# A change to a kernel

A Trainium2 kernel in raw Bass. Each change is traced through the code before it is run; then its result is given, and at the end why.

## The inputs

From the reference program:

~~~python
kernel_name = 'mk_metaformer_d1_conv_nchw128_r2_7d71d3'
_drawn_inputs = setup_inputs
def setup_inputs(seed: int=0):
    np.random.seed(seed)
    _w = jnp.asarray
    def _rec_inputs():
        import jax
        import jax.numpy as jnp
        _gk = jax.random.key(seed)
        x = 7.22e-05 + 1 * jax.random.normal(jax.random.fold_in(_gk, 1), (16, 64, 32, 32), jnp.float32)
        return x
    x = _rec_inputs()
    def _L0_conv_setup():
        import jax, jax.numpy as jnp
        import numpy as np
        from jax import lax
        def _conv2d_nchw(x, w, pad_h):
            return lax.conv_general_dilated(x, w, window_strides=(1, 1), padding=((pad_h, pad_h), (0, 0)), dimension_numbers=('NCHW', 'OIHW', 'NCHW'))
        key = jax.random.key(seed)
        ks = jax.random.split(key, 7)
        B, C, S, W = (16, 64, 32, 32)
        NH = 64
        return {'image': jax.random.normal(ks[0], (B, C, S, W), dtype=jnp.float32), 'w_itos': jax.random.normal(ks[1], (4 * NH, C, 3, 1), dtype=jnp.float32) * 0.05, 'b_itos': jax.random.normal(ks[2], (4 * NH,), dtype=jnp.float32) * 0.05, 'w_stos': jax.random.normal(ks[3], (4 * NH, NH, 3, 1), dtype=jnp.float32) * 0.05, 'b_stos': jax.random.normal(ks[4], (4 * NH,), dtype=jnp.float32) * 0.05, 'h0': jax.random.normal(ks[5], (NH, W, 1), dtype=jnp.float32), 'c0': jax.random.normal(ks[6], (NH, W, 1), dtype=jnp.float32)}
    _L0_conv_all = _L0_conv_setup()
    _L0_conv_in = {k: v for k, v in _L0_conv_all.items() if k in ('w_itos', 'b_itos', 'w_stos', 'b_stos', 'h0', 'c0')}
    del _L0_conv_all
    def _L0_ffn_setup():
        import jax, jax.numpy as jnp
        import numpy as np
        B, S, D, E, H, O, K = (256, 1024, 64, 32, 256, 64, 8)
        key = jax.random.key(seed)
        k0, k1, k2, k3 = jax.random.split(key, 4)
        x = jax.random.normal(k0, (B, S, D), dtype=jnp.float32)
        gate_w = jax.random.normal(k1, (E, D), dtype=jnp.float32) * (1.0 / np.sqrt(D))
        gate_b = jnp.zeros((E,), dtype=jnp.float32)
        weight1 = jax.random.uniform(k2, (E, D + 1, H), dtype=jnp.float32, minval=-1.0, maxval=1.0) * (1.0 / np.sqrt(D + 1))
        weight2 = jax.random.uniform(k3, (E, H + 1, O), dtype=jnp.float32, minval=-1.0, maxval=1.0) * (1.0 / np.sqrt(H + 1))
        return {'x': x, 'gate_w': gate_w, 'gate_b': gate_b, 'weight1': weight1, 'weight2': weight2}
    _L0_ffn_all = _L0_ffn_setup()
    _L0_ffn_in = {k: v for k, v in _L0_ffn_all.items() if k in ('gate_w', 'gate_b', 'weight1', 'weight2')}
    del _L0_ffn_all
    return {'x': x, 'L0_conv_w_itos': _L0_conv_in['w_itos'], 'L0_conv_b_itos': _L0_conv_in['b_itos'], 'L0_conv_w_stos': _L0_conv_in['w_stos'], 'L0_conv_b_stos': _L0_conv_in['b_stos'], 'L0_conv_h0': _L0_conv_in['h0'], 'L0_conv_c0': _L0_conv_in['c0'], 'L0_ffn_gate_w': _L0_ffn_in['gate_w'], 'L0_ffn_gate_b': _L0_ffn_in['gate_b'], 'L0_ffn_weight1': _L0_ffn_in['weight1'], 'L0_ffn_weight2': _L0_ffn_in['weight2']}
def setup_inputs(seed=0):
    import zlib
    import numpy as np
    out = dict(_drawn_inputs(seed))
    spreads = {'L0_ffn_gate_b': (0.0, 0.1)}
    factors = {'L0_conv_b_stos': 3.137,
     'L0_ffn_gate_w': 8.0,
     'L0_ffn_weight1': 8.0,
     'L0_ffn_weight2': 8.0}
    for name, (base, spread) in spreads.items():
        noise = np.random.default_rng([zlib.crc32(name.encode()), seed]).standard_normal(out[name].shape)
        drawn = base * np.exp(spread * noise) if base else spread * noise
        out[name] = jnp.asarray(drawn.astype(out[name].dtype))
    for name, factor in factors.items():
        out[name] = (out[name] * factor).astype(out[name].dtype)
    return out
~~~

## The kernel

This version passes the check below. Parts that the changes do not touch are left out, as marked.

~~~python
from contextlib import ExitStack
import concourse.bass as bass
from concourse import mybir
F32 = mybir.dt.float32
F16 = mybir.dt.float16
ACT = mybir.ActivationFunctionType
ALU = mybir.AluOpType
AX = mybir.AxisListType
B, C, S, W = 16, 64, 32, 32
E, K, H = 32, 8, 256
NB = B // 2
COLS = NB * W
RT = 4
TOK = RT * W
NT = S // RT
NG = NB // 2
QUAD = 4
GATES = 4 * C
GATE_ORDER = (3, 2, 0, 1)
PAD = W + 2
W_STACKS = ((0, 0, 0), (0, 1, 1), (1, 0, 0), (1, 1, 1), (1, 2, 2), (0, 0, 1), (1, 0, 1))
X_PARTS, H_PARTS, X_PAIR, H_PAIR = (0, 1), (2, 3, 4), 5, 6
EPS_CONV, EPS_FFN = 1e-6, 1e-5
DMA = 16
BN = 6
X_LOADS = ((0, 1), (1, 2), (2, 4), (4, 8))
AHEAD = 4
class Tile:
    def __init__(self, n, half, par):
        self.n, self.half, self.par = n, half, par
    def shift(self, d):
        p = self.par + d
        return Tile(self.n + d, self.half + p // 2, p % 2)
def known(v):
    return isinstance(v, int)
def wait(eng, sem, value):
    if not known(value) or value > 0:
        eng.wait_ge(sem, value)
def metaformer(nc, x, w_itos, b_itos, w_stos, b_stos, h0, c0, gate_w, gate_b, w1, w2, out, scratch0, scratch1):
    ctx = ExitStack()
    with ctx:
        def sb(name, shape, dt=F32):
            return ctx.enter_context(nc.sbuf_tensor(name, shape, dt))
        def sem(name):
            return ctx.enter_context(nc.semaphore(name))
# ... lines 46 to 61 left out
        b2 = sb("b2", [C, E])
        xc = sb("xc", [128, NB, NT, TOK])
        st0 = sb("st0", [128, B, BN])
        v0 = sb("v0", [128, 4, B])
# ... lines 66 to 85 left out
        x1t = sb("x1t", [128, 2, NB, TOK])
        xtok = sb("xtok", [128, NT, B, C])
        st1 = sb("st1", [128, B, BN])
        v1 = sb("v1", [128, 4, B])
        r1 = sb("r1", [128, B])
        r1t = sb("r1t", [B, TOK])
        rfs = sb("rfs", [128, NT, B])
        rbf = sb("rbf", [128, NG, TOK])
        lgr = sb("lgr", [128, NG, TOK])
        lg = sb("lg", [128, NG, NT, TOK])
        top = sb("top", [128, NG, K])
        top_e = sb("top_e", [128, NG, K])
# ... lines 98 to 105 left out
        tail_room = x_stks[:, :, :, :, :].rearrange("p a b c k -> p (a b c k)").bitcast(F32)
        unpicked = [tail_room[:, NT * TOK * p:NT * TOK * p + NT * TOK] for p in range(2)]
        y = tail_room[:, 2 * NT * TOK:].rearrange("p (a k) -> p a k", a=2)
        hid = xtok[:, 0:2, :, :].rearrange("p a b c -> p (a b c)").rearrange("p (q h) -> p q h", h=H)
        hid_t = rb_xr[:, :, :].rearrange("p a (q k j) -> p (a q) k j", k=2, j=128)
# ... lines 111 to 115 left out
        psum = [ctx.enter_context(nc.psum_tensor(f"ps{i}", [128, 512], F32)) for i in range(8)]
# ... lines 117 to 119 left out
        PICK_BANKS = psum[4:6] + psum[0:2]
        HID_BANKS = psum[0:2] + psum[4:6]
        HT_BANKS = psum[2:4] + psum[6:8]
        Y_BANKS = psum[4:8]
# ... lines 124 to 132 left out
        s_lgr = sem("s_lgr")
# ... lines 134 to 148 left out
        s_r0c = sem("s_r0c")
        s_scr0 = sem("s_scr0")
        s_rb = sem("s_rb")
        s_xr = sem("s_xr")
# ... lines 153 to 178 left out
        s_lg = sem("s_lg")
        s_lgm = sem("s_lgm")
# ... lines 181 to 205 left out
        NSTK = 10
        def half(h):
            return slice(C * h, C * h + C)
        def hi_rows(h):
            return slice(C * h, C * h + C)
        def lo_rows(h):
            return slice(C * (1 - h), C * (1 - h) + C)
        block = ctx.enter_context(nc.Block())
        @block.sync
        def _(q):
            def store_r0(n):
                q.wait_ge(s_r0c, n + 1)
                if n:
                    q.wait_ge(s_scr0, DMA * n)
                q.dma_start(scratch0[n], r0t[:, n % 2, :]).then_inc(s_scr0, DMA)
            def spread_r0(t):
                if known(t.n):
                    q.wait_ge(s_scr0, DMA * (t.n + 1))
                for h in range(2):
                    q.dma_start(rb[half(h), :, :],
                                scratch0[bass.ds(t.n, 1)].rearrange("n (b h) t -> h (n b) t", h=2)[h]
                                .partition_broadcast(C)) \
                        .then_inc(s_rb, DMA)
            def stack_x(t):
                q.wait_ge(s_xlo, t.n + 1)
                if not (known(t.n) and t.n < 1):
                    q.wait_ge(s_conv, RT * t.n - 3)
                for h in range(2):
                    parts, pair, below = x_parts[t.par][h], x_pair[t.par][h], x_pair[1 - t.par][h]
                    q.dma_start(parts[0:C, :, :], x_hi[half(h), :, :]).then_inc(s_stk, DMA)
                    q.dma_start(parts[C:2 * C, :, :], x_lo[half(h), :, :]).then_inc(s_stk, DMA)
                    q.dma_start(pair[0:C, 1:RT, :], x_hi[half(h), 0:RT - 1, :]).then_inc(s_stk, DMA)
                    q.dma_start(pair[C:2 * C, :, :], x_hi[half(h), :, :]).then_inc(s_stk, DMA)
                    q.dma_start(below[0:C, 0:1, :], x_hi[half(h), RT - 1:RT, :]).then_inc(s_stk, DMA)
            def spread_r1(t):
                q.wait_ge(s_r1c, t.n + 1)
                q.dma_start(scratch1[:, :], r1t[:, :]).then_inc(s_scr1, DMA)
                q.wait_ge(s_scr1, DMA * (t.n + 1))
                r_g = scratch1.rearrange("(g q) t -> q g t", q=QUAD)
                for k in range(QUAD):
                    q.dma_start(rbf[E * k:E * k + E, :, :], r_g[k].partition_broadcast(E)).then_inc(s_rbf, DMA)
            def keep_x1(t):
                q.wait_ge(s_x1, RT * (t.n + 1))
                q.dma_start(xc[:, :, bass.ds(t.n, 1), :], x1t[:, t.par, :, :].unsqueeze(2)).then_inc(s_x1f, DMA)
            def phase(t, first=False, last=False):
                if not last:
                    spread_r0(t.shift(1))
                if first:
                    for n in range(AHEAD, AHEAD + 2):
                        store_r0(n)
                if not first:
                    keep_x1(t.shift(-1))
                if not last:
                    stack_x(t.shift(1))
                if first:
                    for n in range(AHEAD + 2, NT):
                        store_r0(n)
                if not first:
                    spread_r1(t.shift(-1))
            t0, t7 = Tile(0, 0, 0), Tile(NT - 1, (NT - 1) // 2, 1)
            def load_x(k):
                a, b = X_LOADS[k]
                for h in range(2):
                    q.dma_start(xc[half(h), :, a:b, :], x_cm[h, :, :, a * TOK:b * TOK]
                                .rearrange("c b (n t) -> c b n t", t=TOK)).then_inc(s_x[k], DMA)
            load_x(0)
            for a in range(2):
                for n, w in enumerate((w_itos, w_stos)):
                    q.dma_start(w_rows[:, a, n, :], w[128 * a:128 * a + 128].rearrange("o c k one -> o (c k one)")) \
                        .then_inc(s_wld, DMA)
            load_x(1)
            for h in range(2):
# ... lines 278 to 283 left out
                    q.dma_start(b_rows[:, n, half(h)], b.rearrange("(g c) -> g c", c=C)).then_inc(s_wld2, DMA)
            load_x(2)
            q.wait_ge(s_zero, 1)
            for h in range(2):
                q.dma_start(gw_rows[E * h:E * h + E, C * h:C * h + C], gate_w).then_inc(s_wld2, DMA)
            for k in range(QUAD):
                q.dma_start(gbias[E * k:E * k + E, :], gate_b.unsqueeze(1)).then_inc(s_wld2, DMA)
            q.dma_start(b2_rows[:, :], w2[:, H, :]).then_inc(s_wld2, DMA)
            store_r0(0)
            spread_r0(t0)
            load_x(3)
            for n in range(1, AHEAD - 1):
                store_r0(n)
            stack_x(t0)
            for n in range(AHEAD - 1, AHEAD):
                store_r0(n)
            phase(t0, first=True)
            q.dma_start(w1s[:, :, :], w1.rearrange("e k h -> k e h")).then_inc(s_w12, DMA)
            for k in range(2):
                q.dma_start(w2s[:, k, :, :], w2[:, 128 * k:128 * k + 128, :].rearrange("e k o -> k e o")) \
                    .then_inc(s_w12, DMA)
            q.wait_ge(s_scr0, DMA * NT)
            with q.Fori(0, (NT - 2) // 2) as k:
                t = Tile(2 * k + 1, k, 1)
                phase(t)
                phase(t.shift(1))
            phase(t7, last=True)
            keep_x1(t7)
            spread_r1(t7)
            for b in range(NB):
                q.wait_ge(s_ye, 2 * b + 2)
                for h in range(2):
                    q.dma_start(out_cm[h, :, b, :], y[half(h), b % 2, :]).then_inc(s_out[b % 2], DMA)
            for p in range(2):
                q.wait_ge(s_out[p], DMA * NB)
        @block.gpsimd
        def _(p):
            p.memset(gw_rows[:, :], 0.0).then_inc(s_zero, 1)
            p.memset(ident[:, :], 0.0).then_inc(s_const, 1)
            p.wait_ge(s_const, 1)
            p.affine_select(out=ident[:, :], in_=ident[:, :], compare_op=ALU.not_equal, fill=1.0,
                            base=0, pattern=[[-1, 128]], channel_multiplier=1).then_inc(s_const, 1)
            p.memset(pow_exp[:, :], -0.5).then_inc(s_const, 1)
# ... lines 327 to 334 left out
            def rsqrt0(n):
                p.wait_ge(s_fin0, 5 * (n + 1))
                wait(p, s_r0t, n)
                p.tensor_tensor(r0[:, :], v0[:, 1, :], pow_exp[:, :], ALU.pow).then_inc(s_r0, 1)
            def rsqrt1(t):
                p.wait_ge(s_fin1, 5 * (t.n + 1))
                p.tensor_tensor(r1[:, :], v1[:, 1, :], pow_exp[:, :], ALU.pow).then_inc(s_r1, 1)
            def residual(t, i):
                n = RT * t.n + i
                p.wait_ge(s_h32, n + 1)
                rows = slice(W * i, W * i + W)
                p.tensor_tensor(x1t[:, t.par, :, rows].unsqueeze(2), xc[:, :, bass.ds(t.n, 1), rows],
                                h32[:, i % 2, :].rearrange("p (b w) -> p b w", w=W).unsqueeze(2), ALU.add) \
                    .then_inc(s_x1, 1)
            def scale_logits(t):
                p.wait_ge(s_lgr, t.n + 1)
                p.wait_ge(s_rbf, QUAD * DMA * (t.n + 1))
                p.tensor_tensor(lg[:, :, bass.ds(t.n, 1), :], lgr[:, :, :].unsqueeze(2), rbf[:, :, :].unsqueeze(2),
                                ALU.mult).then_inc(s_lgm, 1)
            def scale_rows(t, before, skip):
                p.wait_ge(s_rb, 2 * DMA * (t.n + 1))
                wait(p, s_xlo, t.n)
                order = "p b n (s w) -> p (n s) b w"
                p.tensor_tensor(xr[:, :, :, :], xc[:, :, skip:, :][:, :, bass.ds(before, 1), :].rearrange(order, w=W),
                                rb[:, :, :].rearrange("p b (s w) -> p s b w", w=W), ALU.mult).then_inc(s_xr, 1)
            def phase(t, first=False, last=False):
                for i in range(RT):
                    residual(t, i)
                    if i == 0 and not last:
                        scale_rows(t.shift(1), t.n, 1)
                    if first and AHEAD + i < NT:
                        rsqrt0(AHEAD + i)
                    if i == 1 and not first:
                        rsqrt1(t.shift(-1))
                if not first:
                    p.wait_ge(s_x1f, DMA * t.n)
                    scale_logits(t.shift(-1))
            t0, t7 = Tile(0, 0, 0), Tile(NT - 1, (NT - 1) // 2, 1)
            rsqrt0(0)
            p.wait_ge(s_wt, len(W_STACKS))
            p.memset(pool_t[:, :, :], 0.0).then_inc(s_const2, 1)
            p.wait_ge(s_const2, 1)
            p.memset(pool_t[C:C + 1, :, :], 1.0).then_inc(s_const2, 1)
            p.wait_ge(s_const2, 2)
            scale_rows(t0, 0, 0)
            for n in range(1, AHEAD):
                rsqrt0(n)
            phase(t0, first=True)
            with p.Fori(0, (NT - 2) // 2) as k:
                t = Tile(2 * k + 1, k, 1)
                phase(t)
                phase(t.shift(1))
            phase(t7, last=True)
            rsqrt1(t7)
            scale_logits(t7)
        @block.scalar
        def _(a):
            def row_scale_parts(t):
                a.wait_ge(s_xr, t.n + 1)
                wait(a, s_stk, DMA * NSTK * t.n)
                a.activation(x_hi[:, :, :], xr[:, :, :, :].rearrange("p s b w -> p s (b w)"), ACT.Copy) \
                    .then_inc(s_xhi, 1)
            def hi_part(n, slot, par):
                for h in range(2):
                    a.activation(h_stk[par][h][hi_rows(h), :, 1:W + 1],
                                 h32[half(h), slot, :].rearrange("p (b w) -> p b w", w=W), ACT.Copy) \
                        .then_inc(s_hhi, 1)
            def step(t, i):
                n, par = RT * t.n + i, i % 2
                a.wait_ge(s_gof, n + 1)
                wait(a, s_h32, n)
                a.activation(sg_o[:, :], ps_of[par][:, 0:COLS], ACT.Sigmoid, bias=bias[:, 3:4]).then_inc(s_so, 1)
                wait(a, s_cell, n)
                a.activation(sg_f[:, :], ps_of[par][:, COLS:2 * COLS], ACT.Sigmoid, bias=bias[:, 2:3]) \
                    .then_inc(s_sf, 1)
                a.wait_ge(s_h32, n + 1)
                hi_part(n, par, 1 - par)
                a.wait_ge(s_gig, n + 1)
                a.activation(sg_i[:, :], ps_ig[par][:, 0:COLS], ACT.Sigmoid, bias=bias[:, 0:1]).then_inc(s_ig, 1)
                a.activation(th_g[:, :], ps_ig[par][:, COLS:2 * COLS], ACT.Tanh, bias=bias[:, 1:2]) \
                    .then_inc(s_ig, 1)
            def keep_tokens(t):
                for k in range(2):
                    a.wait_ge(s_ft, 2 * t.n + k + 1)
                    a.activation(xtok[:, bass.ds(t.n, 1), 8 * k:8 * k + 8, :].rearrange("p t b c -> p t (b c)"),
                                 ps_t[k][:, :].unsqueeze(1), ACT.Copy).then_inc(s_xtok, 1)
            def keep_logits(t):
                a.wait_ge(s_lg, t.n + 1)
                a.activation(lgr[:, :, :].rearrange("p g t -> p (g t)"), ps_lg[:, :], ACT.Copy).then_inc(s_lgr, 1)
            def phase(t, first=False, last=False):
                step(t, 0)
                if not first:
                    keep_tokens(t.shift(-1))
                step(t, 1)
                if not last:
                    row_scale_parts(t.shift(1))
                step(t, 2)
                if not first:
                    keep_logits(t.shift(-1))
                step(t, 3)
            for n in range(len(W_STACKS)):
                a.wait_ge(s_wt, min(n // 2 * 2 + 2, len(W_STACKS)))
                a.activation(w_hi[:, n, :], psum[n // 2][:, GATES * (n % 2):GATES * (n % 2) + GATES], ACT.Copy) \
                    .then_inc(s_whi, 1)
            a.wait_ge(s_init, 4 * DMA)
            a.wait_ge(s_const, 11)
            hi_part(-1, 1, 0)
            t0, t7 = Tile(0, 0, 0), Tile(NT - 1, (NT - 1) // 2, 1)
            row_scale_parts(t0)
            a.wait_ge(s_wbias, 1)
            phase(t0, first=True)
            with a.Fori(0, (NT - 2) // 2) as k:
                t = Tile(2 * k + 1, k, 1)
                phase(t)
                phase(t.shift(1))
            phase(t7, last=True)
            keep_tokens(t7)
            a.wait_ge(s_lgm, NT - 1)
            keep_logits(t7)
            for g in range(NG):
                a.wait_ge(s_sub, 2 * g + 2)
                tokens = lg[:, g, :, :].rearrange("p t k -> p (t k)")
                a.activation(tokens, tokens, ACT.Exp, bias=gb_sub[:, g:g + 1], accum_out=esum[:, g:g + 1]) \
                    .then_inc(s_exp, 1)
                a.activation(top_e[:, g, :], top[:, g, :], ACT.Exp, bias=gb_sub[:, g:g + 1]).then_inc(s_exp, 1)
            a.wait_ge(s_po, 1)
            a.wait_ge(s_const2, 2)
            a.activation(pool_t[0:C, :, 0:B], psum[3][0:C, :].rearrange("p (i e) -> p e i", e=E), ACT.Copy) \
                .then_inc(s_pot, 1)
            for k in range(4):
# ... lines 465 to 468 left out
        def _(v):
            def variances(t, st, var, s_bn, count, s_fin, eps):
                v.wait_ge(s_bn, count)
                v.tensor_tensor(var[:, 0, :], st[:, :, 1], st[:, :, 4], ALU.subtract).then_inc(s_fin, 1)
                v.tensor_scalar(var[:, 1, :], st[:, :, 2], 1.0 / C, eps, ALU.mult, ALU.add).then_inc(s_fin, 1)
                v.wait_ge(s_fin, 5 * t.n + 2)
                v.scalar_tensor_tensor(var[:, 2, :], var[:, 0, :], 0.25, var[:, 0, :], ALU.mult, ALU.mult) \
                    .then_inc(s_fin, 1)
                v.scalar_tensor_tensor(var[:, 3, :], st[:, :, 5], 1.0 / C, var[:, 1, :], ALU.mult, ALU.add) \
                    .then_inc(s_fin, 1)
                v.wait_ge(s_fin, 5 * t.n + 4)
                v.tensor_tensor(var[:, 1, :], var[:, 2, :], var[:, 3, :], ALU.add).then_inc(s_fin, 1)
            def stats0(n):
                t = Tile(n, n // 2, n % 2)
                wait(v, s_r0, n)
                for k in range(2):
                    v.wait_ge(s_p0t, 2 * t.n + k + 1)
                    for b in range(8):
                        ins = v.bn_stats(st0[:, 8 * k + b, :], ps_t[k][:, C * b:C * b + C])
                    ins.then_inc(s_bn0, 1)
                variances(t, st0, v0, s_bn0, 2 * t.n + 2, s_fin0, EPS_CONV)
            def keep_r0t(n):
                v.wait_ge(s_r0t, n + 1)
                wait(v, s_scr0, DMA * (n - 1))
                v.tensor_copy(r0t[:, n % 2, :], ps_r[0:B, 0:TOK]).then_inc(s_r0c, 1)
            def lo_rows_of_x(t):
                v.wait_ge(s_xhi, t.n + 1)
                wait(v, s_stk, DMA * NSTK * t.n)
                v.tensor_tensor(x_lo[:, :, :], xr[:, :, :, :].rearrange("p s b w -> p s (b w)"), x_hi[:, :, :],
                                ALU.subtract).then_inc(s_xlo, 1)
            def lo_part(n, slot, par):
                for h in range(2):
                    v.wait_ge(s_hhi, 2 * (n + 1) + h + 1)
                    v.tensor_tensor(h_stk[par][h][lo_rows(h), :, 1:W + 1],
                                    h32[half(h), slot, :].rearrange("p (b w) -> p b w", w=W),
                                    h_stk[par][h][hi_rows(h), :, 1:W + 1], ALU.subtract).then_inc(s_hlo, 1)
                for h in range(2):
                    hi = h_stk[par][h][hi_rows(h), :, 1:W + 1]
                    v.tensor_copy(h_pair[par][h][0:C, :, 1:W + 1], hi).then_inc(s_hpair, 1)
                    v.tensor_copy(h_pair[par][h][C:2 * C, :, 0:W], hi).then_inc(s_hpair, 1)
            def step(t, i):
                n, par = RT * t.n + i, i % 2
                v.wait_ge(s_so, n + 1)
                wait(v, s_cell, n)
                if not (known(t.n) and n < 2):
                    v.wait_ge(s_x1, n - 1)
                v.tensor_tensor(h32[:, par, :], cell[:, par, :], sg_o[:, :], ALU.mult).then_inc(s_h32, 1)
                lo_part(n, par, 1 - par)
                v.wait_ge(s_sf, n + 1)
                v.tensor_tensor(fc[:, :], sg_f[:, :], cell[:, par, :], ALU.mult).then_inc(s_prod, 1)
                v.wait_ge(s_ig, 2 * n + 2)
                v.tensor_tensor(ig[:, :], sg_i[:, :], th_g[:, :], ALU.mult).then_inc(s_prod, 1)
                v.wait_ge(s_prod, 2 * n + 2)
                v.tensor_tensor(cell[:, 1 - par, :], fc[:, :], ig[:, :], ALU.add).then_inc(s_cell, 1)
            def stats1(t):
                v.wait_ge(s_xtok, 2 * t.n + 2)
                for b in range(B):
                    ins = v.bn_stats(st1[:, b, :], xtok[:, bass.ds(t.n, 1), b, :].rearrange("p t c -> p (t c)"))
                ins.then_inc(s_bn1, 1)
                variances(t, st1, v1, s_bn1, t.n + 1, s_fin1, EPS_FFN)
            def keep_r1(t):
                v.wait_ge(s_r1, t.n + 1)
                v.tensor_copy(rfs[:, bass.ds(t.n, 1), :], r1[:, :].unsqueeze(1)).then_inc(s_rfs, 1)
                v.wait_ge(s_r1t, t.n + 1)
                v.tensor_copy(r1t[:, :], ps_r[0:B, 0:TOK]).then_inc(s_r1c, 1)
            def phase(t, first=False, last=False):
                for i in range(RT):
                    step(t, i)
                    if first and AHEAD + i < NT:
                        stats0(AHEAD + i)
                    if first:
                        keep_r0t(AHEAD + i - 1)
                    if i == 0 and not first:
                        stats1(t.shift(-1))
                    if i == 1 and not last:
                        lo_rows_of_x(t.shift(1))
                    if i == 2 and not first:
                        keep_r1(t.shift(-1))
                if first:
                    keep_r0t(NT - 1)
            t0, t7 = Tile(0, 0, 0), Tile(NT - 1, (NT - 1) // 2, 1)
            for k in range(QUAD):
                for h in range(2):
                    v.memset(mask[E * k:E * k + E, h:h + 1], float(k % 2 == h)).then_inc(s_mask, 1)
            stats0(0)
            v.wait_ge(s_wld, 4 * DMA)
            for m in range(2):
                v.tensor_reduce(w_mean[:, m, :], w_rows[:, m, 0, :].rearrange("p (c k) -> p k c", k=3)[:, 0:2, :],
                                AX.X, ALU.add).then_inc(s_wstep, 1)
            v.wait_ge(s_wstep, 2)
            v.tensor_scalar(w_mean[:, :, :], w_mean[:, :, :], 1.0 / C, None, ALU.mult).then_inc(s_wstep, 1)
            v.wait_ge(s_wstep, 3)
            for n, (src, *taps) in enumerate(W_STACKS):
                for m in range(2):
                    for d, tap in enumerate(taps):
                        rows = w_rows[:, m, src, tap:3 * C:3]
                        dst = w_stack[:, m, n, C * d:C * d + C]
                        if src == 0:
                            v.tensor_scalar(dst, rows, w_mean[:, m, tap:tap + 1], None, ALU.subtract) \
                                .then_inc(s_wstep, 1)
                        else:
                            v.tensor_copy(dst, rows).then_inc(s_wstep, 1)
            for n in range(len(W_STACKS)):
# ... lines 572 to 580 left out
            v.wait_ge(s_gws, 2)
            v.tensor_scalar(gw_mean[:, :], gw_mean[:, :], 1.0 / C, None, ALU.mult).then_inc(s_gws, 1)
            v.wait_ge(s_gws, 3)
            for h in range(2):
                blk = gw_rows[E * h:E * h + E, C * h:C * h + C]
                v.tensor_scalar(blk, blk, gw_mean[E * h:E * h + E, :], None, ALU.subtract).then_inc(s_gws, 1)
            v.wait_ge(s_gwt, 1)
            v.tensor_copy(bias[:, :], ps_lg[:, 448:452]).then_inc(s_wbias, 1)
            v.tensor_copy(gw[:, :], ps_lg[:, 256:256 + 2 * E]).then_inc(s_gwc, 1)
            v.tensor_copy(b2[:, :], ps_lg[0:C, 384:384 + E]).then_inc(s_gwc, 1)
            v.wait_ge(s_init, 4 * DMA)
            lo_part(-1, 1, 0)
            keep_r0t(1)
            stats0(3)
            keep_r0t(2)
            lo_rows_of_x(t0)
            phase(t0, first=True)
            with v.Fori(0, (NT - 2) // 2) as k:
                t = Tile(2 * k + 1, k, 1)
                phase(t)
                phase(t.shift(1))
            phase(t7, last=True)
            stats1(t7)
            keep_r1(t7)
            def tokens(g):
                return lg[:, g, :, :].rearrange("p t k -> p (t k)")
            def best(g):
                v.max(top[:, g, :], tokens(g)).then_inc(s_top, 1)
                v.wait_ge(s_top, g + 1)
                v.tensor_tensor(gb_max[:, g:g + 1], top[:, g, 0:1], gbias[:, :], ALU.add).then_inc(s_sub, 1)
                v.wait_ge(s_sub, 2 * g + 1)
                v.tensor_tensor(gb_sub[:, g:g + 1], gbias[:, :], gb_max[:, g:g + 1], ALU.subtract).then_inc(s_sub, 1)
            def pick(g):
                v.wait_ge(s_exp, 2 * g + 2)
                wait(v, s_pick, g - 1)
                v.match_replace(unpicked[g % 2], top_e[:, g, :], tokens(g), 0.0).then_inc(s_unp, 1)
                v.reciprocal(rsum[:, g:g + 1], esum[:, g:g + 1]).then_inc(s_rsum, 1)
                v.wait_ge(s_unp, g + 1)
                v.tensor_tensor(tokens(g), tokens(g), unpicked[g % 2], ALU.subtract).then_inc(s_pick, 1)
            def keep_picks(g):
                wait(v, s_pool, g - 1)
                for k in range(2):
                    v.wait_ge(s_pt, 2 * g + k + 1)
                    scale = rfs[:, 4 * k:4 * k + 4, QUAD * g:QUAD * g + QUAD].unsqueeze(3) \
                        .to_broadcast([128, 4, QUAD, E])
                    v.tensor_tensor(pick_t[:, g % 2, 4 * k:4 * k + 4, :].rearrange("p t (q e) -> p t q e", e=E),
                                    PICK_BANKS[2 * (g % 2) + k][:, :].rearrange("p (t q e) -> p t q e", q=QUAD, e=E),
                                    scale, ALU.mult).then_inc(s_ptm, 1)
            v.wait_ge(s_lgm, NT)
            v.wait_ge(s_x1f, DMA * NT)
            best(0)
            best(1)
# ... lines 633 to 667 left out
            for n in range(2 * NB):
                b, k = n // 2, n % 2
                v.wait_ge(s_y, n + 1)
                if b >= 2 and k == 0:
                    v.wait_ge(s_out[b % 2], 2 * DMA * (b // 2))
                v.tensor_tensor(y[:, b % 2, 512 * k:512 * k + 512], Y_BANKS[n % 4][:, :],
                                xc[:, b, 4 * k:4 * k + 4, :].rearrange("p t k -> p (t k)"), ALU.add).then_inc(s_ye, 1)
        @block.tensor
        def _(pe):
            def turn(out_, in_, rows):
                return pe.transpose(out_, in_, ident[0:rows, 0:rows])
            def conv_rows(t, i):
                n, par = RT * t.n + i, i % 2
                if i == 0:
                    pe.wait_ge(s_stk, DMA * NSTK * (t.n + 1))
                if not (known(t.n) and n < 2):
                    pe.wait_ge(s_ig, 2 * (n - 1))
                for gate in range(4):
                    bank = (ps_of, ps_ig)[gate // 2][par]
                    cols = slice(COLS * (gate % 2), COLS * (gate % 2) + COLS)
                    gate_w = slice(C * GATE_ORDER[gate], C * GATE_ORDER[gate] + C)
                    above = x_parts[1 - t.par if i == 0 else t.par]
                    for m, (w, stack, row) in enumerate(((w_hi[:, X_PARTS[0], gate_w], above, (i - 1) % RT),
                                                         (w_hi[:, X_PARTS[1], gate_w], x_parts[t.par], i),
                                                         (w_lo[:, X_PAIR, gate_w], x_pair[t.par], i))):
                        for h in range(2):
                            ins = pe.matmul(bank[half(h), cols], w, stack[h][:, row, :],
                                            start=gate % 2 == 0 and m == 0, stop=False)
                ins.then_inc(s_conv, 1)
            def conv_state(t, i):
                n, par = RT * t.n + i, i % 2
                pe.wait_ge(s_hlo, 2 * n + 2)
                for pair in range(2):
                    bank = (ps_of, ps_ig)[pair][par]
                    for m, (w, stack, tap) in enumerate([(w_hi, h_stk, 0), (w_hi, h_stk, 1), (w_hi, h_stk, 2),
                                                         (w_lo, h_stk, 2), (w_lo, h_pair, 0)]):
                        n_stack = H_PAIR if m == 4 else H_PARTS[tap]
                        if m == 4 and pair == 0:
                            pe.wait_ge(s_hpair, 4 * n + 4)
                        for gate in (2 * pair, 2 * pair + 1):
                            cols = slice(COLS * (gate % 2), COLS * (gate % 2) + COLS)
                            for h in range(2):
                                ins = pe.matmul(bank[half(h), cols], w[:, n_stack, C * GATE_ORDER[gate]:][:, 0:C],
                                                stack[par][h][:, :, tap:tap + W], start=False,
                                                stop=m == 4 and gate % 2 == 1)
                    ins.then_inc((s_gof, s_gig)[pair], 1)
            def turn_in(n):
                pe.wait_ge(s_x[[n < b for _, b in X_LOADS].index(True)], 2 * DMA)
                for k in range(2):
                    wait(pe, s_bn0, 2 * (n - 1) + k + 1)
                    for b in range(4):
                        ins = turn(ps_t[k][:, 128 * b:128 * b + 128], xc[:, 4 * k + b, n, :], 128)
                    ins.then_inc(s_p0t, 1)
            def turn_r0(n):
                pe.wait_ge(s_r0, n + 1)
                wait(pe, s_r0c, n)
                turn(ps_r[0:B, 0:TOK], r0[:, :], 128).then_inc(s_r0t, 1)
            def turn_x1(t):
                pe.wait_ge(s_x1, RT * (t.n + 1))
                for k in range(2):
                    for b in range(4):
                        ins = turn(ps_t[k][:, 128 * b:128 * b + 128], x1t[:, t.par, 4 * k + b, :], 128)
                    ins.then_inc(s_ft, 1)
            def logits(t):
                for g in range(NG):
                    for j in range(2):
                        ins = pe.matmul(ps_lg[C * j:C * j + C, TOK * g:TOK * g + TOK], gw[:, :],
                                        x1t[:, t.par, 2 * g + j, :], start=g == 0, stop=g == NG - 1)
                ins.then_inc(s_lg, 1)
            def turn_r1(t):
                pe.wait_ge(s_r1, t.n + 1)
                turn(ps_r[0:B, 0:TOK], r1[:, :], 128).then_inc(s_r1t, 1)
            def phase(t, first=False, last=False):
                for i in range(RT):
                    conv_state(t, i)
                    if first and AHEAD + i < NT:
                        turn_in(AHEAD + i)
                    if i == 0 and not first:
                        turn_x1(t.shift(-1))
                    if i == 1 and not first:
                        logits(t.shift(-1))
                    if i < RT - 1:
                        conv_rows(t, i + 1)
                    elif not last:
                        conv_rows(t.shift(1), 0)
                    if first:
                        turn_r0(AHEAD + i - 1)
                    if i == 2 and not first:
                        turn_r1(t.shift(-1))
                if first:
                    turn_r0(NT - 1)
            t0, t7 = Tile(0, 0, 0), Tile(NT - 1, (NT - 1) // 2, 1)
            pe.wait_ge(s_const, 2)
            turn_in(0)
            for n in range(len(W_STACKS)):
                pe.wait_ge(s_wstep, 3 + 4 * (n + 1))
                for m in range(2):
                    ins = turn(psum[n // 2][:, GATES * (n % 2) + 128 * m:][:, 0:128], w_stack[:, m, n, :], 128)
                ins.then_inc(s_wt, 1)
            turn_in(1)
            turn_r0(0)
            turn_in(2)
            pe.wait_ge(s_gws, 5)
            turn(ps_lg[:, 256:256 + 2 * E], gw_rows[:, :], 2 * E)
            turn(ps_lg[0:C, 384:384 + E], b2_rows[:, :], E)
            turn(ps_lg[:, 448:452], b_rows[:, 0, :], 4).then_inc(s_gwt, 1)
            turn_r0(1)
            turn_in(3)
            turn_r0(2)
            pe.wait_ge(s_const, 15)
            pe.wait_ge(s_wlo, len(W_STACKS))
            conv_rows(t0, 0)
            pe.wait_ge(s_gwc, 2)
            phase(t0, first=True)
            with pe.Fori(0, (NT - 2) // 2) as k:
                t = Tile(2 * k + 1, k, 1)
                phase(t)
                phase(t.shift(1))
            phase(t7, last=True)
            turn_x1(t7)
            logits(t7)
            turn_r1(t7)
            def turn_picks(g):
                pe.wait_ge(s_pick, g + 1)
                wait(pe, s_ptm, 2 * (g - 1))
                for k in range(2):
                    for m in range(4):
                        ins = turn(PICK_BANKS[2 * (g % 2) + k][:, 128 * m:128 * m + 128], lg[:, g, 4 * k + m, :], 128)
                    ins.then_inc(s_pt, 1)
            def pool(g):
                pe.wait_ge(s_ptm, 2 * g + 2)
                for m in range(NT):
                    for k in range(QUAD):
                        ins = pe.matmul(psum[2][E * k:E * k + E, C * g:C * g + C], pick_t[:, g % 2, m, E * k:E * k + E],
                                        xtok[:, m, QUAD * g + k, :], start=g + m == 0,
                                        stop=g == NG - 1 and m == NT - 1)
                ins.then_inc(s_pool, 1)
            turn_picks(0)
# ... lines 806 to 828 left out
            for e in range(E):
                if e % 8 == 0:
                    pe.wait_ge(s_hte, e // 8 + 1)
                for k in range(2):
                    ins = pe.matmul(psum[0][0:C, B * e:B * e + B], w2s[:, k, e, :],
                                    hid_t[:, e // QUAD, k, E * (e % QUAD):E * (e % QUAD) + B],
                                    start=e + k == 0, stop=e == E - 1 and k == 1)
            ins.then_inc(s_o, 1)
            pe.wait_ge(s_oe, 1)
# ... lines 838 to 842 left out
            for n in range(2 * NB):
# ... lines 844 to 846 left out
                pe.matmul(Y_BANKS[n % 4][:, :], o_blk[C * j:C * j + C, g, :, :].rearrange("p h c -> p (h c)"),
                          lg[C * j:C * j + C, g, 4 * k:4 * k + 4, :].rearrange("p t k -> p (t k)"),
                          start=True, stop=True).then_inc(s_y, 1)
_INS = ["x", "L0_conv_w_itos", "L0_conv_b_itos", "L0_conv_w_stos", "L0_conv_b_stos", "L0_conv_h0", "L0_conv_c0",
        "L0_ffn_gate_w", "L0_ffn_gate_b", "L0_ffn_weight1", "L0_ffn_weight2"]
def kernel(**inputs):
    import numpy as np
    import concourse.bacc as bacc
    from concourse.bass_utils import run_bass_kernel_spmd
    nc = bacc.Bacc("TRN2", target_bir_lowering=False, num_devices=1)
    arrays, args = {}, []
    for name in _INS:
        a = np.ascontiguousarray(inputs[name])
        arrays[f"in_{name}"] = a
        args.append(nc.dram_tensor(f"in_{name}", a.shape, F32, kind="ExternalInput").ap())
    args.append(nc.dram_tensor("out", (B, C, S, W), F32, kind="ExternalOutput").ap())
    args.append(nc.dram_tensor("scratch0", (NT, B, TOK), F32, kind="Internal").ap())
    args.append(nc.dram_tensor("scratch1", (B, TOK), F32, kind="Internal").ap())
# ... lines 865 to 868 left out
~~~

## The check

Each version is built for the chip and then run in the instruction-level simulator with its race detector on. The run must end, and the outputs must be finite and agree with the reference within bounds. A version can fail by a data race, a semaphore race, a deadlock, NaN or inf, wrong values, a read of memory that it has not written, or a refusal by the build. The simulator fills memory that was never written with NaN and refuses most reads of bytes that still belong to an earlier tile.

## Change 1, to the kernel above

~~~diff
--- before.py
+++ after.py
@@ -247,20 +247,18 @@
             def keep_x1(t):
                 q.wait_ge(s_x1, RT * (t.n + 1))
                 q.dma_start(xc[:, :, bass.ds(t.n, 1), :], x1t[:, t.par, :, :].unsqueeze(2)).then_inc(s_x1f, DMA)
-            def phase(t, first=False, last=False):
-                if not last:
+            def phase(t, first=False, left=2):
+                if first:
                     spread_r0(t.shift(1))
+                if left > 0:
+                    stack_x(t.shift(1))
+                if left > 1:
+                    spread_r0(t.shift(2))
                 if first:
-                    for n in range(AHEAD, AHEAD + 2):
+                    for n in range(AHEAD - 1, NT):
                         store_r0(n)
                 if not first:
                     keep_x1(t.shift(-1))
-                if not last:
-                    stack_x(t.shift(1))
-                if first:
-                    for n in range(AHEAD + 2, NT):
-                        store_r0(n)
-                if not first:
                     spread_r1(t.shift(-1))
             t0, t7 = Tile(0, 0, 0), Tile(NT - 1, (NT - 1) // 2, 1)
             def load_x(k):
@@ -295,21 +293,20 @@
             for n in range(1, AHEAD - 1):
                 store_r0(n)
             stack_x(t0)
-            for n in range(AHEAD - 1, AHEAD):
-                store_r0(n)
             phase(t0, first=True)
+            q.wait_ge(s_scr0, DMA * NT)
+            with q.Fori(0, (NT - 4) // 2) as k:
+                t = Tile(2 * k + 1, k, 1)
+                phase(t)
+                phase(t.shift(1))
+            for left in (2, 1, 0):
+                phase(t7.shift(-left), left=left)
+            keep_x1(t7)
+            spread_r1(t7)
             q.dma_start(w1s[:, :, :], w1.rearrange("e k h -> k e h")).then_inc(s_w12, DMA)
             for k in range(2):
                 q.dma_start(w2s[:, k, :, :], w2[:, 128 * k:128 * k + 128, :].rearrange("e k o -> k e o")) \
                     .then_inc(s_w12, DMA)
-            q.wait_ge(s_scr0, DMA * NT)
-            with q.Fori(0, (NT - 2) // 2) as k:
-                t = Tile(2 * k + 1, k, 1)
-                phase(t)
-                phase(t.shift(1))
-            phase(t7, last=True)
-            keep_x1(t7)
-            spread_r1(t7)
             for b in range(NB):
                 q.wait_ge(s_ye, 2 * b + 2)
                 for h in range(2):
@@ -357,11 +354,13 @@
                 order = "p b n (s w) -> p (n s) b w"
                 p.tensor_tensor(xr[:, :, :, :], xc[:, :, skip:, :][:, :, bass.ds(before, 1), :].rearrange(order, w=W),
                                 rb[:, :, :].rearrange("p b (s w) -> p s b w", w=W), ALU.mult).then_inc(s_xr, 1)
-            def phase(t, first=False, last=False):
+            def phase(t, first=False, left=2):
+                if first:
+                    scale_rows(t.shift(1), t.n, 1)
                 for i in range(RT):
                     residual(t, i)
-                    if i == 0 and not last:
-                        scale_rows(t.shift(1), t.n, 1)
+                    if i == 2 and left > 1:
+                        scale_rows(t.shift(2), t.n, 2)
                     if first and AHEAD + i < NT:
                         rsqrt0(AHEAD + i)
                     if i == 1 and not first:
@@ -380,11 +379,12 @@
             for n in range(1, AHEAD):
                 rsqrt0(n)
             phase(t0, first=True)
-            with p.Fori(0, (NT - 2) // 2) as k:
+            with p.Fori(0, (NT - 4) // 2) as k:
                 t = Tile(2 * k + 1, k, 1)
                 phase(t)
                 phase(t.shift(1))
-            phase(t7, last=True)
+            for left in (2, 1, 0):
+                phase(t7.shift(-left), left=left)
             rsqrt1(t7)
             scale_logits(t7)
         @block.scalar
@@ -399,7 +399,7 @@
                     a.activation(h_stk[par][h][hi_rows(h), :, 1:W + 1],
                                  h32[half(h), slot, :].rearrange("p (b w) -> p b w", w=W), ACT.Copy) \
                         .then_inc(s_hhi, 1)
-            def step(t, i):
+            def step(t, i, between=None):
                 n, par = RT * t.n + i, i % 2
                 a.wait_ge(s_gof, n + 1)
                 wait(a, s_h32, n)
@@ -409,6 +409,8 @@
                     .then_inc(s_sf, 1)
                 a.wait_ge(s_h32, n + 1)
                 hi_part(n, par, 1 - par)
+                if between:
+                    keep_tokens(between)
                 a.wait_ge(s_gig, n + 1)
                 a.activation(sg_i[:, :], ps_ig[par][:, 0:COLS], ACT.Sigmoid, bias=bias[:, 0:1]).then_inc(s_ig, 1)
                 a.activation(th_g[:, :], ps_ig[par][:, COLS:2 * COLS], ACT.Tanh, bias=bias[:, 1:2]) \
@@ -421,16 +423,16 @@
             def keep_logits(t):
                 a.wait_ge(s_lg, t.n + 1)
                 a.activation(lgr[:, :, :].rearrange("p g t -> p (g t)"), ps_lg[:, :], ACT.Copy).then_inc(s_lgr, 1)
-            def phase(t, first=False, last=False):
-                step(t, 0)
-                if not first:
-                    keep_tokens(t.shift(-1))
+            def phase(t, first=False, left=2):
+                step(t, 0, between=None if first else t.shift(-1))
+                if first:
+                    row_scale_parts(t.shift(1))
                 step(t, 1)
-                if not last:
-                    row_scale_parts(t.shift(1))
-                step(t, 2)
                 if not first:
                     keep_logits(t.shift(-1))
+                step(t, 2)
+                if left > 1:
+                    row_scale_parts(t.shift(2))
                 step(t, 3)
             for n in range(len(W_STACKS)):
                 a.wait_ge(s_wt, min(n // 2 * 2 + 2, len(W_STACKS)))
@@ -443,11 +445,12 @@
             row_scale_parts(t0)
             a.wait_ge(s_wbias, 1)
             phase(t0, first=True)
-            with a.Fori(0, (NT - 2) // 2) as k:
+            with a.Fori(0, (NT - 4) // 2) as k:
                 t = Tile(2 * k + 1, k, 1)
                 phase(t)
                 phase(t.shift(1))
-            phase(t7, last=True)
+            for left in (2, 1, 0):
+                phase(t7.shift(-left), left=left)
             keep_tokens(t7)
             a.wait_ge(s_lgm, NT - 1)
             keep_logits(t7)
@@ -531,17 +534,19 @@
                 v.tensor_copy(rfs[:, bass.ds(t.n, 1), :], r1[:, :].unsqueeze(1)).then_inc(s_rfs, 1)
                 v.wait_ge(s_r1t, t.n + 1)
                 v.tensor_copy(r1t[:, :], ps_r[0:B, 0:TOK]).then_inc(s_r1c, 1)
-            def phase(t, first=False, last=False):
+            def phase(t, first=False, left=2):
                 for i in range(RT):
                     step(t, i)
+                    if i == 0 and first:
+                        lo_rows_of_x(t.shift(1))
                     if first and AHEAD + i < NT:
                         stats0(AHEAD + i)
                     if first:
                         keep_r0t(AHEAD + i - 1)
                     if i == 0 and not first:
                         stats1(t.shift(-1))
-                    if i == 1 and not last:
-                        lo_rows_of_x(t.shift(1))
+                    if i == 3 and left > 1:
+                        lo_rows_of_x(t.shift(2))
                     if i == 2 and not first:
                         keep_r1(t.shift(-1))
                 if first:
@@ -595,11 +600,12 @@
             keep_r0t(2)
             lo_rows_of_x(t0)
             phase(t0, first=True)
-            with v.Fori(0, (NT - 2) // 2) as k:
+            with v.Fori(0, (NT - 4) // 2) as k:
                 t = Tile(2 * k + 1, k, 1)
                 phase(t)
                 phase(t.shift(1))
-            phase(t7, last=True)
+            for left in (2, 1, 0):
+                phase(t7.shift(-left), left=left)
             stats1(t7)
             keep_r1(t7)
             def tokens(g):
@@ -694,7 +700,7 @@
                             ins = pe.matmul(bank[half(h), cols], w, stack[h][:, row, :],
                                             start=gate % 2 == 0 and m == 0, stop=False)
                 ins.then_inc(s_conv, 1)
-            def conv_state(t, i):
+            def conv_state(t, i, between=None):
                 n, par = RT * t.n + i, i % 2
                 pe.wait_ge(s_hlo, 2 * n + 2)
                 for pair in range(2):
@@ -711,6 +717,8 @@
                                                 stack[par][h][:, :, tap:tap + W], start=False,
                                                 stop=m == 4 and gate % 2 == 1)
                     ins.then_inc((s_gof, s_gig)[pair], 1)
+                    if pair == 0 and between:
+                        turn_x1(between)
             def turn_in(n):
                 pe.wait_ge(s_x[[n < b for _, b in X_LOADS].index(True)], 2 * DMA)
                 for k in range(2):
@@ -737,18 +745,16 @@
             def turn_r1(t):
                 pe.wait_ge(s_r1, t.n + 1)
                 turn(ps_r[0:B, 0:TOK], r1[:, :], 128).then_inc(s_r1t, 1)
-            def phase(t, first=False, last=False):
+            def phase(t, first=False, left=2):
                 for i in range(RT):
-                    conv_state(t, i)
+                    conv_state(t, i, between=None if first or i else t.shift(-1))
                     if first and AHEAD + i < NT:
                         turn_in(AHEAD + i)
-                    if i == 0 and not first:
-                        turn_x1(t.shift(-1))
                     if i == 1 and not first:
                         logits(t.shift(-1))
                     if i < RT - 1:
                         conv_rows(t, i + 1)
-                    elif not last:
+                    elif left > 0:
                         conv_rows(t.shift(1), 0)
                     if first:
                         turn_r0(AHEAD + i - 1)
@@ -779,11 +785,12 @@
             conv_rows(t0, 0)
             pe.wait_ge(s_gwc, 2)
             phase(t0, first=True)
-            with pe.Fori(0, (NT - 2) // 2) as k:
+            with pe.Fori(0, (NT - 4) // 2) as k:
                 t = Tile(2 * k + 1, k, 1)
                 phase(t)
                 phase(t.shift(1))
-            phase(t7, last=True)
+            for left in (2, 1, 0):
+                phase(t7.shift(-left), left=left)
             turn_x1(t7)
             logits(t7)
             turn_r1(t7)
~~~

### Trace

1. Hunks in order.
 - Sync `phase`: `spread_r0` (rb, s_rb) moves one tile ahead, `stack_x` (x stacks, s_stk) goes earlier, and `store_r0(3..7)` comes after them.
 - Sync top level: Fori now has (NT-4)//2 trips, then three phases with left=2,1,0. The w1/w2 loads (s_w12) go to the end.
 - Gpsimd: `scale_rows(t+2)` after residual 2, with skip 2 on xc (xr, s_xr). `scale_rows(t1)` opens phase 0.
 - Scalar: `keep_tokens` (ps_t, xtok, s_xtok) moves inside step 0. `keep_logits` (ps_lg, lgr, s_lgr) moves from after step 2 to after step 1. `row_scale_parts(t+2)` (x_hi, s_xhi) follows step 2.
 - Vector: `lo_rows_of_x(t+2)` (x_lo, s_xlo) at i==3, and t1's at i==0 of phase 0.
 - Tensor: `turn_x1` (ps_t, s_ft) goes between the two pairs of conv_state(t,0).
 - Every engine gets the new loop bounds.

2. Loop bounds. NT is 8, so Fori makes 2 trips: k=0 gives tiles 1,2 and k=1 gives 3,4. Then `t7.shift(-left)` gives 5,6,7. For left=2, p = 1-2 = -1, so half = 3-1 = 2 and par = 1, right for tile 5. For left=1, p = 0 gives half 3 and par 0, right for tile 6. Look-ahead by 2 runs for t=0..5, reaching tile 7. By 1 it runs for t=0..6. Every tile is produced once.

3. New xc index. `xc[:, :, skip:, :][:, :, bass.ds(before, 1), :]` with skip=2 has 6 entries, and before is t.n = 0..5, so tiles 2..7 are read in bounds. keep_x1 in phase t writes tile t-1 and residual reads tile t, so neither touches tile t+2. Tile t+2's load is behind its r0, which came from `turn_in`.

4. Can rb be overwritten while still read? `spread_r0(t+2)` follows `stack_x(t+1)`, which waits `s_xlo, t.n + 1` = t+2. That count comes after lo_rows(t+1), after s_xhi, after s_xr of scale_rows(t+1). For tile 1, stack_x(t0) plays the same part with s_xlo 1. The same chain means spread t's 32 increments were consumed before spread t+1 starts, so the s_rb counts do not mix.

5. scratch0. spread(t1) waits 32 and spread(t2) waits 48, with stores 0..2 issued earlier. Loop tiles are covered by `q.wait_ge(s_scr0, DMA * NT)` before Fori.

6. xr, x_hi and x_lo. scale_rows(t+2) waits s_xlo t+2, so both readers of xr for tile t+1 are done. row_scale_parts(t+2) and lo_rows(t+2) wait s_stk 160(t+2), that is, stack t+1 landed. Both hold for t=0 (320) and t=5 (1120).

7. Stacks. stack_x(t+1) overwrites parts of parity t+1 and row 0 of x_pair of parity t. Its wait is s_conv >= 4(t+1)-3 = 4t+1, so conv_rows(t,0), the last reader of each, is complete. It also waits on s_xlo t+2, which required stack t to be fully landed, so s_stk increments of two tiles cannot mix.

8. Does phase 0 deadlock? Sync needs s_xlo 2 from vector i==0. That needs s_xhi 2 from scalar after step 0, which needs s_xr 2 from gpsimd at the start, which needs spread(t1), already issued. keep_r0t(5) needs s_scr0 64, so store 3, which needs s_r0c 4 from keep_r0t(3) at i==0. scale_rows(t2) after residual 2 needs s_rb 96, and spread(t2) follows stack_x(t1). Scalar then gets s_xr 3 and runs step 3. keep_r0t(7) needs 96, so stores 0..5, whose copies precede it. No cycle.

9. Middle phase t. Scalar's row_scale_parts(t+2) needs residual(t,2), which needs h32 count 4t+3 from vector step 2, fed by scalar step 2 earlier. stack_x(t+1) needs vector's i==3 of phase t-1. Sync got there after spread_r1(t-2), whose s_r1c is given at i==2 of phase t-1. No cycle.

10. turn_x1 between the pairs. It waits s_x1 4t, reached by residual(t-1,3), which needs nothing from pair 1 of conv_state(t,0). In phase 1, could it overwrite ps_t while stats0(7) reads? turn_r0(7) waited `s_r0, n + 1` = 8 earlier on this queue, and rsqrt0(7) waited for s_fin0 40 after those statistics. Scalar consumes s_ft after s_gof, before s_gig, matching the tensor order. For later t, keep_tokens(t-2) precedes scalar's sigmoids of phase t-1, on which s_hlo for conv_state(t,0) depends.

11. keep_logits moved earlier. It writes one single-buffered tile: `a.activation(lgr[:, :, :]...`, guarded only by `a.wait_ge(s_lg, t.n + 1)`. The reader is gpsimd `p.tensor_tensor(lg[...], lgr[:, :, :]...` in scale_logits, run last in its phase. In phase t scalar writes logits of tile t-1, while the old contents are read by scale_logits(t-2) at the end of gpsimd phase t-1. What orders that read before the write?
 - Old placement, after step(t,2): scalar had waited s_h32 4t+3. Vector's step n=4t+2 first did `v.wait_ge(s_x1, n - 1)` = 4t+1, the count given by residual(t,0), which follows scale_logits(t-2) on gpsimd.
 - New placement, after step(t,1): n=4t+1, so scalar holds s_h32 4t+2 and vector held s_x1 >= 4t. That count is reached by residual(t-1,3), which comes before scale_logits(t-2).

12. Numbers for t=2. Gpsimd phase 1 runs residuals 4..7 (s_x1 = 8), waits s_x1f 16, then scale_logits(t0) waits s_lgr 1 and s_rbf 64 and reads lgr. Scalar phase 2 runs step n=8, keep_tokens, step n=9, then keep_logits(t1). For h32 of n=9 vector needs s_x1 >= 8, already true. Former order: h32 of n=10 needed s_x1 >= 9, from residual 8, after the read.

13. Is there another path to that write?
 - s_lg >= 2 comes from logits(t1) in tensor phase 2. Its queue waited s_x1 8 in turn_x1, s_hlo 20 and s_hpair 40 in conv_state(2,1) (vector step n=8, which needs s_x1 7), and s_ig and s_stk 480 at most. None is past residual 7.
 - s_xr: scalar last waited in phase 1 after step 2, for scale_rows(t3), issued after residual 6, too early.
 - s_r1 of rsqrt1(t1) is after the read, but only tensor's turn_r1 at i==2 and vector's keep_r1 at i==2 wait for it, both past this point.
 - s_lgm is the direct signal. Its scalar wait stands only before the final keep_logits(t7), at NT-1.
 - stats1(t1) on vector waits s_xtok and its own s_bn1 and s_fin1.
 So the write and the read have no order for t=2..7. The omitted lines within the scalar body are after the phases or in setup, not between these.

14. Could values be hit as well? The read waits for a scratch1 DMA round trip plus four broadcasts issued behind keep_r1 in phase 1 i==2. A late arrival would let the new logits be multiplied by the old row scale. Whether that occurs depends on timing; the missing order does not.

15. Remaining places. The w1/w2 loads come after all phases, and sync's earlier work does not wait on s_w12. Operands keep their kinds: Pool has only SBUF operands, and ScalarE reads PSUM. The Trainium skill's "The Big Picture" says that engines run in parallel and are ordered only by semaphores, so the lgr pair has no cover from program order.

16. Weighing. Look-ahead, stacks, bounds and progress close. The lgr overwrite by scalar against the gpsimd read is open from phase 2 on, whatever the schedule, because the chain through s_x1 falls short by one. A race on SBUF is the expected first failure. Wrong values would need unlucky timing, and a deadlock has no support.

Verdict before the run: it fails with a data race (chance of passing: 6 in 100).

### Result

The version failed with a data race.

~~~text
RaceCondition: Single-core race (core 0)
WRITE(lgr) without proper synchronization with prior op READ(lgr) which is Pool instruction #45, but this WRITE is only synchronized with Pool instructions through #44.
Prior Instruction I-476 :  PL TensorTensor out=[dt.float32@lg_set:R[Pool_tmp_481][[4096, 128], [1024, 4], [1, 128]]] in=[dt.float32@lgr_set:[[512, 128], [1, 512]], dt.float32@rbf_set:[[512, 128], [1, 512]]] op=AluOpType.mult  update:S[s_lgm]++1
Current Instruction I-826 : ACT Activation wait:S[s_lg]>=R[Activation_tmp_773] out=[dt.float32@lgr_set:[[512, 128], [1, 512]]] in=[dt.float32@ps6_set:[[512, 128], [1, 512]], 0, 1, 0] func=ActivationFunctionType.Copy  update:S[s_lgr]++1
~~~

## Trying a fix

Steps 11 to 13 found it: ACT I-826 is `keep_logits` writing `lgr`, Pool #45 (I-476) is the `scale_logits` read, and ACT is ordered only through #44. `keep_logits` must itself wait for `s_lgm`, the count of the previous tile's read, wherever it is placed.

~~~diff
--- before.py
+++ after.py
@@ -423,4 +423,5 @@
             def keep_logits(t):
                 a.wait_ge(s_lg, t.n + 1)
+                wait(a, s_lgm, t.n)
                 a.activation(lgr[:, :, :].rearrange("p g t -> p (g t)"), ps_lg[:, :], ACT.Copy).then_inc(s_lgr, 1)
             def phase(t, first=False, left=2):
~~~

Before tile t is copied, `s_lgm` at t.n shows that every earlier `scale_logits` has read `lgr`. The new risk is a cycle: that read needs `s_rbf` from `spread_r1`, fed by `keep_r1` at i==2 of the previous phase, and `s_x1f`; all of these precede the waiting scalar step. In the first loop trip the wait is for zero, which is harmless. A second race hidden behind this one remains possible, but the other chains close. Chance of passing: 88 in 100.

The patched version passed the check.

The run confirms that no race is left in the simulator; the patched version was not run on a chip. The wait cures the fault and keeps all of change 1. Of `step(t, 2)` on scalar it newly holds only the `sg_o` and `sg_f` sigmoids behind the read: the `s_h32` wait that follows them was already behind it, since vector first waits for `s_x1` at 4t+1. The words "wherever it is placed" are too strict: at its old place after `step(t, 2)` the copy was ordered without a wait of its own. Before `keep_logits(t7)` it repeats `NT - 1`. "In the first loop trip the wait is for zero" holds only for that trip's first phase; the second waits for 1.

## Why change 1 failed

A single-buffered tile may be rewritten by an engine other than its reader's only after a semaphore, directly or through a chain, shows its last read done. Before the change, the position after `step(t, 2)` gave that order through `s_x1`, with no slack in that chain; except in the last phase, `row_scale_parts` before `step(t, 2)` gave it too, through `s_xr`. The rule comes from the message and the code. The Trainium skill's "The Big Picture" says the engines run in parallel and only semaphores order them, so a chip is exposed too: a late `scale_logits` could multiply new logits by old row scales (not run).

The trace in hindsight. Step 11 decided it, with step 12's numbers for t=2, and step 13's search for other paths is borne out by the message. Step 13 also named `s_lgm` as the direct signal, which is what the patched version waits for.

Step 10 is false in one phrase: keep_tokens(t-2) "precedes scalar's sigmoids of phase t-1". It follows the `sg_o` and `sg_f` sigmoids of that phase's step 0 and precedes `sg_i` and everything later. Its conclusion holds, since `s_hlo` for conv_state(t,0) depends on step 3 of phase t-1.

The patched version keeps the new look-ahead, loop bounds and `turn_x1` placement, which settles the doubts of steps 2 to 10 for the simulator only. Step 14's wrong values were not run.

To carry over. When a copy into a single-buffered tile moves earlier in a software pipeline, recount the indirect semaphore chain that ordered it after the last reader on the other engine; a chain that gives exactly the needed count, with no slack, is lost by moving one step.
